# A change to a kernel

A Trainium2 kernel in raw Bass. Each change is traced through the code before it is run; then its result is given, and at the end why.

## The inputs

From the reference program:

~~~python
kernel_name = 'mk_recurrent_d2_jaxref_r4_9887a3'
~~~

The reference program's inputs, by name, type and shape:

~~~text
L0_attn_hidden_states: float32 [8, 1024, 256]
L0_attn_W_xz: float32 [256, 512]
L0_attn_W_dt: float32 [256, 256]
L0_attn_b_dt: float32 [256]
L0_attn_A_log: float32 [256, 16]
L0_attn_W_B: float32 [256, 16]
L0_attn_W_C: float32 [256, 16]
L0_attn_D_skip: float32 [256]
L0_attn_W_out: float32 [256, 256]
L0_attn_v_th: float32 [256]
L0_ffn_kernel: bfloat16 [256, 256]
L0_ffn_input_scale: float32 [1]
L0_ffn_kernel_scale: float32 [1]
L0_ffn_bias: bfloat16 [256]
L1_attn_Wq: float32 [128, 256]
L1_attn_bq: float32 [128]
L1_attn_Wk: float32 [128, 256]
L1_attn_bk: float32 [128]
L1_attn_Wv: float32 [128, 256]
L1_attn_bv: float32 [128]
L1_attn_Wa: float32 [1, 256]
L1_attn_ba: float32 [1]
L1_attn_Wb: float32 [1, 256]
L1_attn_bb: float32 [1]
L1_attn_Wg: float32 [128, 256]
L1_attn_bg: float32 [128]
L1_attn_Wo: float32 [256, 128]
L1_attn_bo: float32 [256]
L1_ffn_q_w: float32 [256, 256]
L1_ffn_q_b: float32 [256]
L1_ffn_k_w: float32 [256, 128]
L1_ffn_k_b: float32 [128]
L1_ffn_v_w: float32 [256, 128]
L1_ffn_v_b: float32 [128]
L1_ffn_o_w: float32 [256, 256]
L1_ffn_o_b: float32 [256]
L1_ffn_router_w: float32 [256, 8]
L1_ffn_router_b: float32 [8]
L1_ffn_w1: float32 [8, 256, 512]
L1_ffn_b1: float32 [8, 512]
L1_ffn_w2: float32 [8, 512, 256]
L1_ffn_b2: float32 [8, 256]
~~~

## The kernel

This version passes the check below. Parts that the changes do not touch are left out, as marked.

~~~python
from contextlib import ExitStack
import numpy as np
import concourse.bass as bass
from concourse import mybir
F32 = mybir.dt.float32
F32R = mybir.dt.float32r
BF16 = mybir.dt.bfloat16
I32 = mybir.dt.int32
U32 = mybir.dt.uint32
ALU = mybir.AluOpType
ACT = mybir.ActivationFunctionType
AX = mybir.AxisListType
B, T, D = 8, 1024, 256
N = B * T
P = 128
H = D // P
S = 16
TILE = 512
SUB = TILE // P
NT = N // TILE
NP = N // P
# ... lines 22 to 27 left out
NDEC = 7
SCRATCH = {
    "dec": ([P, NP, 7], "float32"),
    "xn0": ([N, D], "float32"), "x_t": ([H, P, N], "float32"), "z_t": ([H, P, N], "float32"),
    "dt_t": ([H, P, N], "float32"), "u_t": ([H, P, N], "float32"), "xq_t": ([H, P, N], "bfloat16"),
    "bc": ([2 * S, N], "float32"), "y_t": ([H, P, N], "float32"), "xmax": ([P, NP], "float32"),
# ... lines 34 to 44 left out
        self.sem, self.per, self.base, self.n = sem, per, 0, 0
# ... lines 46 to 79 left out
    def sb(self, name, shape, dt=F32):
        return self.ctx.enter_context(self.nc.sbuf_tensor(f"{self.phase}_{name}", shape, dt))
    def ps(self, name, shape, dt=F32):
        return self.ctx.enter_context(self.nc.psum_tensor(f"{self.phase}_{name}", shape, dt))
    def sem(self, name):
        return self.nc.alloc_semaphore(name=f"{self.phase}_{name}")
# ... lines 86 to 91 left out
def identity(nc, eng, ident, sem):
    eng.memset(ident[:], 0.0).then_inc(sem, 1)
    eng.wait_ge(sem, 1)
    eng.affine_select(out=ident[:], in_=ident[:], compare_op=ALU.not_equal, fill=1.0, base=0,
                      pattern=[[-1, P]], channel_multiplier=1).then_inc(sem, 1)
def ssm_inputs(nc, A):
    with ExitStack() as ctx:
        m = Memory(nc, ctx, "si")
        two = range(2)
        wxz, wdt, wbc = m.sb("wxz", [P, H, 2 * D]), m.sb("wdt", [P, H, D]), m.sb("wbc", [P, H, 2 * S])
        bdt, sin, rsin = m.sb("bdt", [P, H]), m.sb("sin", [P, 1]), m.sb("rsin", [P, 1])
        ident = m.sb("ident", [P, P])
# ... lines 104 to 108 left out
        xT, zT, dtT, uT = ([m.sb(f"{n}{k}", [P, H, TILE]) for k in two] for n in ("xT", "zT", "dtT", "uT"))
# ... lines 110 to 112 left out
        bc = [m.sb(f"bc{k}", [2 * S, TILE]) for k in two]
# ... lines 114 to 130 left out
        def free(eng, sems, i, par):
            if not isinstance(i, int):
                eng.wait_ge(sems[par], (i - par) * 8)
            elif i >= 2:
# ... lines 135 to 143 left out
        with nc.Block() as block:
            @block.sync
            def _(sp):
# ... lines 147 to 158 left out
                def step(i, par):
                    first, last = isinstance(i, int) and i == 0, isinstance(i, int) and i == NT - 1
                    if not last:
                        rows_out(i + 1, 1 - par, not isinstance(i, int) or i + 3 < NT)
# ... lines 163 to 167 left out
                    if not first:
                        store(i - 1, 1 - par, dt_ready, "dt_t", dtT, dt_st)
                        store(i - 1, 1 - par, u_ready, "u_t", uT, u_st)
# ... lines 171 to 181 left out
                store(NT - 1, (NT - 1) % 2, u_ready, "u_t", uT, u_st)
# ... lines 183 to 189 left out
            def _(pool):
                identity(nc, pool, ident, ident_made)
# ... lines 192 to 200 left out
                def step(i, par):
# ... lines 202 to 206 left out
                    if not isinstance(i, int) or i + 2 < NT:
# ... lines 208 to 212 left out
            def _(dve):
# ... lines 214 to 222 left out
                def normalise(i, par):
                    dve.wait_ge(rstd_ready, i + 1)
                    free(dve, xn_st, i, par)
                    if not isinstance(i, int) or i >= 2:
# ... lines 227 to 232 left out
                def maxima(i, par):
                    dve.wait_ge(xn_ready, i + 1)
                    dve.tensor_reduce(xmax[:, bass.ds(i * SUB, SUB)], xn[par][:], AX.X, ALU.max,
# ... lines 236 to 243 left out
                def dt_part(i, par):
# ... lines 245 to 250 left out
                    dve.tensor_tensor(uT[par][:], dtT[par][:], xT[par][:], ALU.mult).then_inc(u_ready, 1)
                def step(i, par):
                    first, last = isinstance(i, int) and i == 0, isinstance(i, int) and i == NT - 1
# ... lines 254 to 261 left out
                    dve.tensor_copy(bc[par][:], psD[0:2 * S, 0, :]).then_inc(bc_ready, 1)
                    if not first:
                        dt_part(i - 1, 1 - par)
                    if not isinstance(i, int) or i + 2 < NT:
# ... lines 266 to 277 left out
            def _(act):
                def front(i):
                    act.wait_ge(xT_psum, i + 1)
                    if not isinstance(i, int) or i:
                        act.wait_ge(z_psum, i)
                    act.activation(xnT[:], psT[:], ACT.Copy).then_inc(xnT_ready, 1)
                    act.activation(xb[:], psT[:], ACT.Copy).then_inc(xb_ready, 1)
                    act.wait_ge(xb_ready, i + 1)
                    if not isinstance(i, int) or i:
                        act.wait_ge(xq_ready, i)
                    act.activation(v8[:], xb[:], ACT.Copy, scale=rsin[:, 0:1]).then_inc(v8_ready, 1)
                def step(i, par):
                    if not isinstance(i, int) or i < NT - 1:
# ... lines 291 to 293 left out
                    act.activation(zT[par][:], psZ[:], ACT.Copy).then_inc(z_ready, 1)
                    act.wait_ge(dt_psum, i + 1)
                    if not isinstance(i, int) or i:
# ... lines 297 to 302 left out
                    act.activation(mag[:], mag[:], ACT.Exp, scale=-1.0).then_inc(exp_ready, 1)
# ... lines 304 to 310 left out
            def _(pe):
                def transposes(i, par):
                    pe.wait_ge(xn_ready, i + 1)
                    if not isinstance(i, int) or i:
                        pe.wait_ge(xnT_ready, i)
                        pe.wait_ge(xb_ready, i)
                    for s in range(SUB):
                        for h in range(H):
                            last = pe.transpose(psT[:, h, s * P:(s + 1) * P], xn[par][:, s, h * P:(h + 1) * P], ident[:])
# ... lines 320 to 324 left out
                def step(i, par):
                    later = not isinstance(i, int) or i > 0
# ... lines 327 to 332 left out
                    if later:
                        pe.wait_ge(vb_ready, H * i)
                    project(psD[0:2 * S, 0, :], [wbc[:, k, :] for k in range(H)], xnT).then_inc(bc_psum, 1)
                    if later:
                        pe.wait_ge(z_ready, i)
                    for h in range(H):
                        last = project(psZ[:, h, :], [wxz[:, k, D + h * P:D + (h + 1) * P] for k in range(H)], xnT)
                    last.then_inc(z_psum, 1)
                    if not isinstance(i, int) or i < NT - 1:
                        transposes(i + 1, 1 - par)
                    pe.wait_ge(bc_ready, i + 1)
                    pe.wait_ge(x_ready, i + 1)
                    for h in range(H):
                        last = project(psD[:, h, :], [wdt[:, k, h * P:(h + 1) * P] for k in range(H)], xT[par])
                    last.then_inc(dt_psum, 1)
                pe.wait_ge(ident_made, 2)
                transposes(0, 0)
                pe.wait_ge(weights, 80)
                turns(pe, step)
# ... lines 352 to 358 stand in the diff
    with ExitStack() as ctx:
        m = Memory(nc, ctx, "sc")
        two, three = range(2), range(3)
        a_log, a_neg, a_exp = m.sb("a_log", [P, H, S]), m.sb("a_neg", [P, H, S]), m.sb("a_exp", [P, H, S])
# ... lines 363 to 370 stand in the diff
        b_rows = prod[0:S, :, :].rearrange("p k t -> p (k t)")
        y = [m.sb(f"y{h}", [P, T]) for h in two]
        psI, psY = [m.ps(f"psI{k}", [P, CHUNKS, P]) for k in two], [m.ps(f"psY{h}", [P, T]) for h in two]
        consts, weights, b_loaded = m.sem("consts"), m.sem("weights"), m.sem("b_loaded")
        a_made, a_exp_made = m.sem("a_made"), m.sem("a_exp_made")
# ... lines 376 to 387 stand in the diff
                for k in two:
                    batch(turn * 2 + (k + 1), 1 - k, 2)
            batch(B - 1, 1, 3)
        def diag_count(b, n, h):
            return b * (ND * H) + (DIAG.index(n) * H + h + 1)
        def unit(name, b, h):
            return A[name].rearrange("h p (b t) -> b h p t", t=T)[b, h, :, :]
        with nc.Block() as block:
            @block.sync
            def _(sp):
                sp.dma_start(b_rows, A["bc"][0:S, :]).then_inc(b_loaded, 16)
                sp.dma_start(a_log[:], A["a_log"].rearrange("(h p) n -> p h n", p=P)).then_inc(weights, 16)
                sp.dma_start(skip[:], column(A["d_skip"])).then_inc(weights, 16)
                def load_u(b, k):
                    for h in two:
                        sp.dma_start(u[k][h][:], unit("u_t", b, h)).then_inc(u_loaded[k], 16)
                def load(b, k):
                    for h in two:
                        sp.dma_start(dt[k][h][:], unit("dt_t", b, h)).then_inc(loaded[k], 16)
                        sp.dma_start(x[k][h][:], unit("x_t", b, h)).then_inc(loaded[k], 16)
                def c_load(b, n):
                    row = A["bc"].rearrange("r (b a t) -> b r a t", a=1, t=T)[b, S + n, :, :]
                    sp.dma_start(c_row[n % ROWS][:], row.to_broadcast([P, T])).then_inc(c_loaded[n % ROWS], 16)
                def row_load(b, d):
                    row = A["bc"].rearrange("r (b a t) -> b r a t", a=1, t=T)[b, MIXED[d], :, :]
# ... lines 413 to 417 left out
                def batch(b, k, place):
                    for n in range(S):
# ... lines 420 to 426 left out
                        done = b * PER + (n + 1) * H
                        if n + ROWS < S or place < 3:
                            sp.wait_ge(prod_ready, done)
                            m.settle(sp)
                            if n + ROWS < S:
                                c_load(b, n + ROWS)
                            else:
                                c_load(b + 1, n + ROWS - S)
                        if n in MIXED:
                            d = MIXED.index(n) + 2
                            if d < NX:
                                row_load(b, d)
                            elif place < 3:
# ... lines 440 to 448 left out
                for h in two:
                    store(B - 1, h)
                sp.wait_ge(y_st, 16 * H + 16 * B * H)
            @block.gpsimd
            def _(pool):
                identity(nc, pool, ident, consts)
                def batch(b, k, place):
                    for n in range(S):
                        pool.wait_ge(c_loaded[n % ROWS], b * (S // ROWS * 16) + (n // ROWS + 1) * 16)
                        for h in two:
                            at, slot = b * PER + (n * H + h), (n * H + h) % 4
                            pool.wait_ge(state_ready, at + 1)
                            if place > 1 or n * H + h >= 8:
                                pool.wait_ge(y_added, at - 7)
                            pool.tensor_tensor(prod[:, (n * H + h) % 8, :], state[slot][:],
                                               c_row[n % ROWS][:], ALU.mult).then_inc(prod_ready, 1)
                batches(pool, batch)
            @block.scalar
# ... lines 467 to 480 stand in the diff
                            own = n * H + h
                            at, slot = b * PER + own, own % 4
                            if own == 0:
                                act.wait_ge(loaded[k], (b - k) * 32 + 64)
                            if own in (TURN + 2, TURN + 3) and place < 3:
                                turned(b + 1, 1 - k, own - (TURN + 2))
                            if place > 1 or own >= 4:
# ... lines 488 to 498 stand in the diff
                act.wait_ge(b_turned, 1)
                act.activation(b_col[:].rearrange("p c n -> p (c n)"), psI[0][:].rearrange("p c t -> p (c t)"),
# ... lines 501 to 509 stand in the diff
            def _(pe):
                def turn(b, k, h, dst):
                    for c in range(CHUNKS):
                        last = pe.transpose(dst[:, c, :], u[k][h][:, c * P:(c + 1) * P], ident[:])
                    last.then_inc(u_turned, 1)
                def scan_input(b, k, own, place):
# ... lines 516 to 528 stand in the diff
                    at = b * PER + own
                    if n == 0 and place > 1:
                        pe.wait_ge(y_ready, (b - 1) * H + (h + 1))
                    pe.wait_ge(prod_ready, at + 1)
                    for half in range(T // TILE):
                        cols = slice(half * TILE, (half + 1) * TILE)
                        last = pe.matmul(psY[h][:, cols], ident[:], prod[:, own % 8, cols], start=(n == 0), stop=(n == S - 1))
                    last.then_inc(y_added, 1)
                def batch(b, k, place):
                    for own in range(PER):
                        if own in (TURN - 1, TURN) and place < 3:
                            h = own - (TURN - 1)
                            pe.wait_ge(u_loaded[1 - k], (b + 1 - (1 - k)) * 16 + 32)
                            pe.wait_ge(state_ready, b * PER + (TURN - 1 + h))
                            turn(b + 1, 1 - k, h, psI[h])
                        if own == 0 and place > 1:
                            scan_input(b, k, 1, place)
                        elif own + 1 == PER and place < 3:
                            scan_input(b + 1, 1 - k, 0, place + 1)
                        elif H < own + 1 < PER and (own + 1) // H in DIAG:
                            scan_input(b, k, own + 1, place)
                        if own >= LAG:
                            add(b, own - LAG, place)
                        elif place > 1:
                            add(b - 1, own + PER - LAG, place - 1)
                pe.wait_ge(consts, 2)
                pe.wait_ge(b_loaded, 16)
                columns = psI[0][:].rearrange("p c t -> p (c t)")
                for c in range(NP):
                    last = pe.transpose(columns[:, c * S:(c + 1) * S], b_rows[:, c * P:(c + 1) * P], ident[0:S, 0:S])
                last.then_inc(b_turned, 1)
                pe.wait_ge(u_loaded[0], 32)
                turn(0, 0, 0, psI[1])
                pe.wait_ge(b_ready, 1)
                turn(0, 0, 1, psI[0])
                pe.wait_ge(uT_ready, 2)
                for h in two:
                    scan_input(0, 0, h, 1)
                batches(pe, batch)
                for own in range(PER - LAG, PER):
                    add(B - 1, own, 3)
            @block.vector
            def _(dve):
                def mix(b, k, own, place):
                    d, h = MIXED.index(own // H), own % H
                    dve.wait_ge(u_loaded[k], (b - k) * 16 + 32)
                    dve.wait_ge(row_loaded[d % 2], b * (NX // 2 * 16) + (d // 2 + 1) * 16)
                    dve.wait_ge(state_ready, b * PER + own - 1)
                    if own - TURN in two and place < 3:
                        dve.wait_ge(uT_ready, (b + 1) * H + (h + 1))
                    dve.tensor_tensor(psI[h][:].rearrange("p c t -> p (c t)"), u[k][h][:], b_row[d % 2][:], ALU.mult).then_inc(mixed, 1)
                def output(b, k, h):
                    dve.wait_ge(loaded[k], (b - k) * 32 + 64)
                    dve.wait_ge(y_added, (b + 1) * PER - (1 - h))
                    if not isinstance(b, int) or b > 0:
# ... lines 584 to 586 left out
                def batch(b, k, place):
                    for own in range(PER):
                        at, slot = b * PER + own, own % 4
                        n, h = own // H, own % H
                        if n in DIAG:
                            dve.wait_ge(inp_ready, diag_count(b, n, h))
                        else:
                            dve.wait_ge(mixed, b * (NX * H) + (MIXED.index(n) * H + h + 1))
                        dve.wait_ge(dec_ready, at + 1)
                        if place > 1 or own >= 4:
                            dve.wait_ge(prod_ready, at - 3)
                        dve.tensor_tensor_scan(state[slot][:], dec[slot][:], psI[h][:].rearrange("p c t -> p (c t)"), 0.0,
                                               ALU.mult, ALU.add).then_inc(state_ready, 1)
                        if (own + 1) // H in MIXED:
# ... lines 601 to 609 left out
def ssm_output(nc, A):
    with ExitStack() as ctx:
# ... lines 612 to 618 left out
        two, SETS = range(2), 4
# ... lines 620 to 648 left out
        def known(i):
            return isinstance(i, int)
        def yz_at(i, k):
            return (i - k) * (48 // SETS) + 48
        with nc.Block() as block:
# ... lines 654 to 694 left out
            def _(act):
                act.wait_ge(vbias_ready, 1)
                def spikes(i, k):
# ... lines 698 to 701 left out
                    for h in range(H):
                        act.activation(spike[k % 2][:, h, :], y[k][:, h, :], ACT.Tanh, bias=vbias[:, h:h + 1],
                                       scale=5.0).then_inc(spike_ready, 1)
                    act.activation(open_[k % 2][:], z[k][:], ACT.Tanh, scale=0.5).then_inc(open_ready, 1)
                def product(i, k):
# ... lines 707 to 709 left out
                    for c in range(SUB):
                        act.activation(g0[:, c, :], psG[k % 2][:, c, :], ACT.Copy,
                                       scale=per_tok[:, bass.ds(i * SUB + c, 1)]).then_inc(g0_ready, 1)
                def step(i, k):
# ... lines 714 to 716 left out
                    act.activation(gs[:], g1[k % 2][:], ACT.Exp, scale=-1.0).then_inc(gs_ready, 1)
# ... lines 718 to 722 left out
                    act.activation(grec[k % 2][:], glog[:], ACT.Exp, scale=-1.0).then_inc(grec_ready, 1)
# ... lines 724 to 756 left out
            def _(dve):
# ... lines 758 to 799 left out
                def joined(i, par):
# ... lines 801 to 808 left out
                    elif i >= 2:
# ... lines 810 to 837 left out
class Stages:
    def __init__(self, sem, *names):
        self.sem, self.names, self.at = sem, names, 0
# ... lines 841 to 844 left out
    def wait(self, eng, turn, name):
        eng.wait_ge(self.sem, turn * len(self.names) + (self.names.index(name) + 1))
# ... lines 847 to 850 left out
def delta_inputs(nc, A):
    WIDE = 2 * C + 2
    with ExitStack() as ctx:
        m = Memory(nc, ctx, "di")
        two = range(2)
        wraw, btok = m.sb("wraw", [P, H, 2, WIDE]), m.sb("btok", [P, 2, WIDE])
        fraw = m.sb("fraw", [P, 3, H, C])
        wt = [m.sb(f"wt{part}", [P, H, 2, WIDE], F32R) for part in two]
        wf = [m.sb(f"wf{part}", [P, 3, H, C], F32R) for part in two]
        bg, fqb, fkb, fqs = m.sb("bg", [P, 1]), m.sb("fqb", [P, 1]), m.sb("fkb", [P, 1]), m.sb("fqs", [P, 1])
        ident, half = m.sb("ident", [P, P]), m.sb("half", [P, SUB])
# ... lines 862 to 865 left out
        xT = [[m.sb(f"xT{k}{part}", [P, H, TILE], F32R) for part in two] for k in two]
# ... lines 867 to 869 left out
        qk, part = m.sb("qk", [P, 2, TILE]), [m.sb(f"part{k}", [P, 2, 2, TILE]) for k in two]
# ... lines 871 to 873 left out
        ident_made, half_made, moments_kept, moments_st = (m.sem(n) for n in ("ident", "half", "moments_kept", "moments_st"))
# ... lines 875 to 884 left out
        def free(eng, sems, per, i, par):
            if not isinstance(i, int):
                eng.wait_ge(sems[par], (i - par) * 8 * per)
            elif i >= 2:
                eng.wait_ge(sems[par], (i // 2) * 16 * per)
        def later(eng, sem, value):
            if not isinstance(value, int) or value > 0:
# ... lines 892 to 900 left out
        def has(i, ahead):
            return not isinstance(i, int) or i + ahead < NT
        with nc.Block() as block:
            @block.sync
            def _(sp):
                def load(i, par):
                    sp.dma_start(x[par][:], rows("x1", i)).then_inc(loaded[par], 16)
                def step(i, par, b):
# ... lines 909 to 924 left out
                    for n, name in enumerate(("qs", "ks")):
                        for j in range(NH // 4):
                            dst = A[name].rearrange("b j k q (s t) -> b j s q k t", t=TILE)[b, j, par, :, :, :]
                            sp.dma_start(dst, part[par][j * 32:(j + 1) * 32, :, n, :]).then_inc(part_st[par], 16)
# ... lines 929 to 960 left out
            def _(pool):
                identity(nc, pool, ident, ident_made)
# ... lines 963 to 978 left out
                def step(i, par, b):
# ... lines 980 to 983 left out
                    pool.tensor_tensor(part[par][:, 1, :, :], qk[:], part[par][:, 0, :, :], ALU.subtract).then_inc(part1_ready, 1)
# ... lines 985 to 989 left out
            def _(act):
                act.wait_ge(weights, 16 * WEIGHTS)
                act.wait_ge(padded, 2)
                act.activation(wt[0][:].rearrange("p h k w -> p (h k w)"), wraw[:].rearrange("p h k w -> p (h k w)"), ACT.Copy).then_inc(w_head, 1)
                act.activation(wf[0][:].rearrange("p f h c -> p (f h c)"), fraw[:].rearrange("p f h c -> p (f h c)"), ACT.Copy).then_inc(w_head, 1)
                act.wait_ge(fqs_ready, 1)
                def head(i, par):
                    act.wait_ge(turned, i + 1)
                    later(act, tok_psum, SUB * (i - 1))
                    act.activation(xT[par][0][:], psT[:], ACT.Copy).then_inc(x_head, 1)
# ... lines 1000 to 1008 left out
                def step(i, par, b):
# ... lines 1010 to 1014 left out
                    act.activation(qk[:, 0, :], psF[1][:], ACT.Identity, bias=fqs[:, 0:1], scale=float(HD) ** -0.5).then_inc(f_ready, 1)
# ... lines 1016 to 1021 left out
                    act.activation(part[par][:, 0, :, :].bitcast(F32R), qk[:], ACT.Copy).then_inc(part0_ready, 1)
# ... lines 1023 to 1026 left out
            def _(pe):
                pe.wait_ge(ident_made, 2)
                def turn(i, par):
                    pe.wait_ge(xn_ready, SUB * i + SUB)
                    later(pe, x_rest, i)
                    for s in range(SUB):
                        for h in range(H):
                            last = pe.transpose(psT[:, h, s * P:(s + 1) * P], xn[par][:, s, h * P:(h + 1) * P], ident[:])
# ... lines 1035 to 1066 left out
            def _(dve):
# ... lines 1068 to 1078 left out
                def normalise(i, par):
                    dve.wait_ge(rstd_ready, i + 1)
                    later(dve, turned, i - 1)
                    dve.tensor_copy(moments[:, 0, bass.ds(i * SUB, SUB)], mv[:, :, 0]).then_inc(moments_kept, 1)
                    dve.tensor_copy(moments[:, 1, bass.ds(i * SUB, SUB)], rstd[:]).then_inc(moments_kept, 1)
# ... lines 1084 to 1099 left out
                def step(i, par, b):
                    collect(i, par, 0)
                    if not isinstance(i, int) or i > 0:
# ... lines 1103 to 1125 left out
def delta_invert(nc, A):
    with ExitStack() as ctx:
        m = Memory(nc, ctx, "dv")
        TURNS = NT // 2
        ident, ones, tri, strict = (m.sb(n, [P, P]) for n in ("ident", "ones", "tri", "strict"))
# ... lines 1131 to 1135 left out
        dec = m.sb("dec", [P, NP, NDEC])
        W = [P, SUB, P]
        two = range(2)
        kd, qd, qg = ([m.sb(f"{n}{k}", W) for k in two] for n in ("kd", "qd", "qg"))
        col = [m.sb(f"col{k}", [P, SUB, NDEC]) for k in two]
        tl, df, dd, ds, dm = ([m.sb(f"{n}{k}", W) for k in two] for n in ("tl", "df", "dd", "ds", "dm"))
# ... lines 1142 to 1157 left out
        pool_f = [Stages(m.sem(f"pool_f{k}"), "ds", "dm", "nb", "x0", "nto0", "nto1", "nto2") for k in two]
# ... lines 1159 to 1163 left out
        def last_turn(at, eng, t, name):
            if not isinstance(t, int):
                at.wait(eng, t - 1, name)
            elif t:
                at.wait(eng, t - 1, name)
        def stored(eng, sem, t, per=1):
            if not isinstance(t, int) or t:
# ... lines 1171 to 1175 left out
        with nc.Block() as block:
# ... lines 1177 to 1213 left out
            def _(pool):
                pool.memset(ones[:], 1.0).then_inc(masks, 1)
                pool.memset(ident[:], 0.0).then_inc(masks, 1)
# ... lines 1217 to 1219 left out
                pool.affine_select(out=ident[:], in_=ident[:], compare_op=ALU.not_equal, fill=1.0, base=0,
                                   pattern=[[-1, P]], channel_multiplier=1).then_inc(masks, 1)
                pool.affine_select(out=tri[:], in_=ones[:], compare_op=ALU.is_ge, fill=0.0, base=0,
                                   pattern=[[1, P]], channel_multiplier=-1).then_inc(masks, 1)
                pool.affine_select(out=strict[:], in_=ones[:], compare_op=ALU.is_ge, fill=0.0, base=-1,
                                   pattern=[[1, P]], channel_multiplier=-1).then_inc(masks, 1)
                for w, t_ in zip((16, 32, 64), same):
                    view = t_[:].rearrange("p (n w) -> p n w", w=w)
                    pool.affine_select(out=view, in_=view, compare_op=ALU.is_ge, fill=0.0, base=0,
                                       pattern=[[-w, P // w], [0, w]], channel_multiplier=1).then_inc(masks, 1)
                pool.wait_ge(masks, 11)
                for w, t_ in zip((16, 32, 64), same):
                    view = t_[:].rearrange("p (n w) -> p n w", w=w)
                    pool.affine_select(out=view, in_=view, compare_op=ALU.is_ge, fill=0.0, base=w - 1,
# ... lines 1234 to 1241 left out
                pool.dma_start(A["dec"], dec[:]).then_inc(dec_st, 16)
                def front(t):
                    for par in two:
                        act_f[par].wait(pool, t, "dd")
                        last_turn(dve_f[par], pool, t, "nf")
                        pool_f[par].done(pool.tensor_tensor(ds[par][:], dd[par][:], over_chunks(strict[:]), ALU.mult), "ds")
                    for par in two:
                        pool_f[par].wait(pool, t, "ds")
                        stored(pool, front_st[par], t, FRONT_DMAS)
                        pool_f[par].done(pool.tensor_tensor(dm[par][:], ds[par][:], over_chunks(ident[:]), ALU.add), "dm")
# ... lines 1252 to 1255 left out
                    for par in two:
                        pool_f[par].wait(pool, t, "nb")
                        last_turn(dve_d[par], pool, t, "x1")
                        pool_f[par].done(pool.tensor_tensor(x0[par][:], over_chunks(ident[:]), nb[par][:], ALU.subtract), "x0")
# ... lines 1260 to 1268 left out
            def _(act):
# ... lines 1270 to 1272 left out
                act.activation(mag[:], mag[:], ACT.Exp, scale=-1.0).then_inc(pre_act, 1)
                act.activation(be[:], ab[:, :, 1], ACT.Exp, scale=-1.0).then_inc(pre_act, 1)
# ... lines 1275 to 1277 left out
                act.activation(dec[:, :, EXP_G], g[:], ACT.Exp).then_inc(pre_act, 1)
                act.activation(dec[:, :, EXP_END], gl[:], ACT.Exp).then_inc(pre_act, 1)
                act.activation(dw[:], diff[:], ACT.Exp).then_inc(pre_act, 1)
                def scaled_q(t, par):
# ... lines 1282 to 1284 left out
                    for s in range(SUB):
                        ins = act.activation(qg[par][:, s, :], qd[par][:, s, :], ACT.Copy, scale=col[par][:, s, EXP_G:EXP_G + 1])
# ... lines 1287 to 1290 left out
                def turned_q(t, par):
                    pe_f[par].wait(act, t, "qT")
                    stored(act, front_st[par], t, FRONT_DMAS)
                    act_f[par].done(act.activation(qt[par][:], psF[par][:], ACT.Copy), "qt")
                def decays(t, par):
                    dve_f[par].wait(act, t, "df")
                    last_turn(pool_f[par], act, t, "ds")
                    act_f[par].done(act.activation(dd[par][:], df[par][:], ACT.Exp), "dd")
                def turned_qg(t, par):
                    pe_f[par].wait(act, t, "qgT")
                    act_f[par].done(act.activation(qgt[par][:], psF[par][:], ACT.Copy), "qgt")
                def turned_n(t, par):
                    pe_f[par].wait(act, t, "nT")
                    last_turn(pool_f[par], act, t, "nto2")
                    act_f[par].done(act.activation(ntf[par][:], psF[par][:], ACT.Copy), "ntf")
                def kept(t, name, dst, bank):
                    for par in two:
                        pe_d[par].wait(act, t, name)
                        act_d[par].done(act.activation(dst[par][:], ps[par][bank][:], ACT.Copy), name)
# ... lines 1310 to 1338 left out
            def _(pe):
# ... lines 1340 to 1348 left out
                def turned(dst, src):
                    for s in range(SUB):
                        out = pe.transpose(dst[:, s, :], src[:, s, :], ident[:])
# ... lines 1352 to 1445 left out
            def _(dve):
# ... lines 1447 to 1455 left out
                dve.reciprocal(dec[:, :, BETA], be[:]).then_inc(pre_dve, 1)
                dve.tensor_copy(dec[:, :, LOG_A], la[:]).then_inc(pre_dve, 1)
                dve.tensor_copy(dec[:, :, LOG_G], g[:]).then_inc(pre_dve, 1)
                dve.wait_ge(pre_act, 7)
                dve.tensor_scalar(dec[:, :, NEG_EXP_G], dec[:, :, EXP_G], -1.0, None, ALU.mult).then_inc(pre_dve, 1)
                dve.wait_ge(pre_dve, 6)
                dve.tensor_tensor(dec[:, :, TO_END_BETA], dw[:], dec[:, :, BETA], ALU.mult).then_inc(pre_dve, 1)
# ... lines 1463 to 1471 left out
                def columns(t, par):
                    last_turn(act_f[par], dve, t, "qg")
                    last_turn(dve_f[par], dve, t, "nf")
                    dve_f[par].done(dve.tensor_copy(col[par][:], dec[:, bass.ds((t * 2 + par) * SUB, SUB), :]), "col")
# ... lines 1476 to 1488 left out
                def weighted(t, par):
                    pe_f[par].wait(dve, t, "gram")
                    pool_f[par].wait(dve, t, "ds")
                    parts(t, par, lambda s: dve.scalar_tensor_tensor(
                        out=nf[par][:, s, :], in0=psF[par][:, s, :], scalar=col[par][:, s, BETA:BETA + 1],
                        in1=ds[par][:, s, :], op0=ALU.mult, op1=ALU.mult), nf_own, "nf")
# ... lines 1495 to 1543 left out
def delta_chunks(nc, A):
    G = B // SUB
    Q = 2 * G
    TURNS = T // P // 2
    with ExitStack() as ctx:
        m = Memory(nc, ctx, "dc")
        W = [P, SUB, P]
        dec, wo, bo = m.sb("dec", [P, NP, NDEC]), m.sb("wo", [P, D]), m.sb("bo", [P, D])
        names = ("kd", "vd", "kt", "qt", "qgt", "inv", "dm", "gate")
        buf = {n: [m.sb(f"{n}{q}", W) for q in range(Q)] for n in names}
        state, stateT = ([m.sb(f"{n}{g}", W) for g in range(G)] for n in ("state", "stateT"))
# ... lines 1555 to 1566 left out
        def before(at, eng, turn, q, name, steps=1):
            if q >= steps:
                at[q - steps].wait(eng, turn, name)
            elif not isinstance(turn, int) or turn:
# ... lines 1571 to 1584 left out
        with nc.Block() as block:
            @block.sync
            def _(sp):
                sp.dma_start(dec[:], A["dec"]).then_inc(weights, 16)
# ... lines 1589 to 1602 left out
            def _(pool):
                for t_ in state + stateT:
# ... lines 1605 to 1611 left out
            def _(act):
                def step(turn, q, _):
# ... lines 1614 to 1616 left out
                    for s in range(SUB):
                        ins = act.activation(wd[:, s, :], psW[:, s, :], ACT.Copy, scale=col[q][:, s, TO_END_BETA:TO_END_BETA + 1])
# ... lines 1619 to 1624 left out
            def _(pe):
# ... lines 1626 to 1638 left out
                def step(turn, q, finish_last):
# ... lines 1640 to 1651 left out
                    for s in range(SUB):
                        last = pe.matmul(psO[:, s, :], state[g][:, s, :], buf["qgt"][q][:, s, :], start=(s == 0), stop=False)
# ... lines 1654 to 1666 left out
            def _(dve):
# ... lines 1668 to 1676 left out
                def scaled(q, dst, src, col_at, plus, op1=ALU.add):
# ... lines 1678 to 1680 left out
                def finish(turn, q):
# ... lines 1682 to 1684 left out
                    parts(turn, q, scaled(q, stateT[g], stateT[g], EXP_END, psWT), st_own, "st")
# ... lines 1686 to 1688 left out
                    elif not isinstance(turn, int) or turn:
                        dve.wait_ge(out_st[q + 2], turn * 16)
                    dve_at[q].done(dve.tensor_tensor(out[q % 2][:], psOut[:], over_chunks(bo[:]), ALU.add), "out")
                def step(turn, q, finish_last):
                    g = q % G
                    view = dec[:].rearrange("p (b c) f -> p b c f", b=B)
                    c = turn * 2 + q // G
                    if not isinstance(turn, int) or turn:
                        act_at[q].wait_before(dve, turn)
                        dve_at[q].wait_before(dve, turn)
                    dve_at[q].done(dve.tensor_copy(col[q][:].rearrange("p b (a f) -> p b a f", a=1),
                                                   view[:, g * SUB:(g + 1) * SUB, bass.ds(c, 1), :]), "col")
# ... lines 1701 to 1704 left out
                    parts(turn, q, scaled(q, r, psK, NEG_EXP_G, buf["vd"][q]), r_own, "r")
# ... lines 1706 to 1711 left out
                    parts(turn, q, scaled(q, am, psA, BETA, buf["dm"][q], ALU.mult), am_own, "am")
                    pe_at[q].wait(dve, turn, "s")
                    before(dve_at, dve, turn, q, "s", G)
                    parts(turn, q, scaled(q, state[g], state[g], EXP_END, psS), s_own, "s")
# ... lines 1716 to 1719 left out
def attention(nc, A):
# ... lines 1721 to 1733 left out
    TURN = 52
    HEADS, KEYED = (1, 0, 3, 2), (0, 2, 1, 3)
    SLOTS, RING = 66, 24
    at_slot = [n if n <= TURN else n + 1 for n in range(BANKS)]
    turn_entry = TURN + 1
# ... lines 1739 to 1742 left out
    with ExitStack() as ctx:
# ... lines 1744 to 1748 left out
        ident = m.sb("ident", [P, P])
# ... lines 1750 to 1770 left out
        with nc.Block() as block:
            @block.sync
            def _(sp):
# ... lines 1774 to 1781 left out
                def maxima_rows(u, j, b):
                    sp.wait_ge(act_done, u * NE + (turn_entry + 2 - NE) if not isinstance(u, int) or u else 1)
# ... lines 1784 to 1820 left out
            def _(pool):
                cleared.make(pool)
                pool.memset(ident[:], 0.0).then_inc(ident_made, 1)
                pool.wait_ge(ident_made, 1)
                pool.affine_select(out=ident[:], in_=ident[:], compare_op=ALU.not_equal, fill=1.0, base=0,
# ... lines 1826 to 1847 left out
            def _(pe):
# ... lines 1849 to 1852 left out
                def maxima(u, j, t, half):
                    h, c = tile_of(t)
                    if half == 0:
                        if t > 1:
                            pe.wait_ge(maxed, u * MT + (t - 1))
                        elif not isinstance(u, int) or u:
# ... lines 1859 to 1864 left out
                def free(u, v):
                    if v >= 3:
                        pe.wait_ge(act_done, u * NE + (v - 1))
                    elif v < 2 and (not isinstance(u, int) or u):
                        pe.wait_ge(act_done, u * NE + v)
                    elif isinstance(u, int) and not u:
                        pe.wait_ge(act_done, 1)
                def turn(u, needed):
# ... lines 1873 to 1875 left out
                    pe.transpose(psS[turn_entry % 3][:, 0:P], top2[:], ident[:]).then_inc(keyed, 1)
# ... lines 1877 to 1894 left out
                def step(u, j, b, s, last_unit, second_last):
# ... lines 1896 to 1901 left out
                    for half in range(NHALF):
# ... lines 1903 to 1906 left out
                        if n == TURN:
# ... lines 1908 to 1917 left out
                pe.transpose(psS[2][:, 0:P], top2[:], ident[:]).then_inc(keyed, 1)
# ... lines 1919 to 1922 left out
                def sequence(b, final):
                    for j in range(NQ):
                        u = b * NQ + j
                        last_unit = final and j == NQ - 1
                        for s, at, over in steps():
                            if not over:
                                step(u, j, b, s, last_unit, final and j == NQ - 2)
                            elif not last_unit:
# ... lines 1931 to 1939 left out
            def _(act):
# ... lines 1941 to 1943 left out
                def turned(u, e):
                    act.wait_ge(keyed, u * NE + (e + 2))
                    act.activation(topT[:], psS[turn_entry % 3][:, 0:P], ACT.Copy).then_inc(act_done, 1)
                def exponentials(u, j, v):
# ... lines 1948 to 1950 left out
                    elif v < RING and v - RING + SLOTS in bank_at:
                        act.wait_ge(summed, u * GROUPS + (bank_at[v - RING + SLOTS] // QUAD + 1))
                    act.activation(probs[:, slot(j, v), :], psS[v % 3][:], ACT.Exp).then_inc(act_done, 1)
                def collect(u, half):
                    act.wait_ge(summed, u * GROUPS + (GROUPS + KC * (half + 1)))
                    act.wait_ge(sums_st[half], u * QUAD * 16 + 16)
                    act.activation(sums[half][:], psV[:], ACT.Copy).then_inc(sums_ready, 1)
# ... lines 1958 to 1972 left out
                act.activation(topT[:], psS[2][:, 0:P], ACT.Copy).then_inc(act_done, 1)
# ... lines 1974 to 1978 left out
            def _(dve):
# ... lines 1980 to 1988 left out
                def minus_max(u, j):
                    dve.wait_ge(maxed, u * MT + MT)
                    if not isinstance(u, int):
                        dve.wait_ge(act_done, u * NE + (turn_entry + 2 - 2 * NE))
                    elif u:
# ... lines 1994 to 2009 left out
        last = pe.matmul(out, a, b, start=start and n == 0, stop=stop and n == len(parts) - 1)
    return last
def route(nc, A, K):
    with ExitStack() as ctx:
        m = Memory(nc, ctx, "er")
        two = range(2)
        wo, rw, rb = m.sb("wo", [P, D]), m.sb("rw", [P, H, E]), m.sb("rb", [P, E])
        ob, b1 = m.sb("ob", [P, H]), m.sb("b1", [P, E, FT])
        ident, before, ones = m.sb("ident", [P, P]), m.sb("before", [P, P]), m.sb("ones", [P, P])
# ... lines 2019 to 2028 left out
        R = [P, CB, E]
        lg, ex, pick0, pick1, mask, place = (m.sb(n, R) for n in ("lg", "ex", "pick0", "pick1", "mask", "place"))
        top = m.sb("top", [P, NP, E])
        index, indexf = m.sb("index", R, U32), m.sb("indexf", R)
# ... lines 2033 to 2048 left out
        biased, ex_ready, own, ranked = m.sem("biased"), m.sem("ex_ready"), m.sem("own"), m.sem("ranked")
# ... lines 2050 to 2068 left out
        with nc.Block() as block:
# ... lines 2070 to 2140 left out
            def _(act):
                def tile(i):
                    act.wait_ge(turned, i + 1)
                    act.activation(rows[:, i * SUB:(i + 1) * SUB, 0:P], psT[i % 2][:], ACT.Copy).then_inc(rows_ready, 1)
                def fold(e):
                    act.wait_ge(folded, e + 1)
                    act.activation(K.w1[0][:, e, :], psW[e % 2][:], ACT.Copy).then_inc(head1, 1)
                    act.wait_ge(raw_loaded[e % 2], 32 * (e // 2 + 1))
                    act.activation(flat(K.w2[0][:, e, :, :]), flat(raw2[e % 2][:]), ACT.Copy).then_inc(head2, 1)
# ... lines 2150 to 2154 left out
                act.activation(foT[:], psA[:, 0:H, :], ACT.Copy).then_inc(act_fo, 1)
                act.wait_ge(pe_wr, 1)
                act.activation(wr[:], psA[:, 2, 0:E], ACT.Copy).then_inc(act_wr, 1)
# ... lines 2158 to 2215 left out
            def _(dve):
                step = Chain(own, 0)
                def then(ins):
# ... lines 2219 to 2316 left out
def compute(nc, A, K):
    with ExitStack() as ctx:
        m = Memory(nc, ctx, "ex")
        two = range(2)
# ... lines 2321 to 2323 left out
        ident = m.sb("ident", [P, P])
# ... lines 2325 to 2351 left out
        with nc.Block() as block:
# ... lines 2353 to 2386 left out
            def _(act):
                def expert(i):
                    return act.value_load(K.tile_expert[0:1, bass.ds(i, 1)], min_val=0, max_val=E - 1)
                def turn_head(i, par):
                    act.wait_ge(turned, i + 1)
                    later(act, hid_psum, FT * (i - 1))
                    act.activation(xT[par][0][:], psT[:].rearrange("p s t -> p (s t)"), ACT.Copy).then_inc(x_head, 1)
                def hidden(i, par):
# ... lines 2395 to 2397 left out
                    for f in range(FT):
                        act.wait_ge(hid_psum, FT * i + (f + 1))
                        act.activation(whole[par][:, f, :], psH[f][:], ACT.Gelu,
                                       bias=K.b1[:, bass.ds(e * FT + f, 1)]).then_inc(hid_ready, 1)
# ... lines 2402 to 2451 left out
            def _(dve):
                def expert(i):
                    return dve.value_load(K.tile_expert[0:1, bass.ds(i, 1)], min_val=0, max_val=E - 1)
                def front(i, par):
                    e = expert(i)
                    later(dve, hid_psum, FT * (i - 1))
                    for part in two:
                        src = K.w1[part][:].rearrange("p e f -> p (e f)")[:, bass.ds(e * FF, FF)]
                        dve.tensor_copy(w1[par][part][:], src.bitcast(F32)).then_inc(w1_ready, 1)
# ... lines 2461 to 2505 left out
def combine(nc, A, K):
    BUFS = 3
    with ExitStack() as ctx:
        m = Memory(nc, ctx, "ec")
        two, bufs = range(2), range(BUFS)
# ... lines 2511 to 2514 left out
        part = m.sb("part", [P, SUB, D])
        moments, shift_ready = m.sem("moments"), m.sem("shift")
        x_loaded, s_loaded, y_loaded = ([m.sem(f"{n}_loaded{k}") for k in bufs] for n in ("x", "s", "y"))
        xn_ready, part_ready, gin_ready, th_ready, half1, res_ready = (
            m.sem(n) for n in ("xn_ready", "part", "gin", "th", "half1", "res"))
# ... lines 2520 to 2522 left out
        with nc.Block() as block:
# ... lines 2524 to 2554 left out
            def _(act):
                def normalise(i):
# ... lines 2557 to 2559 left out
                    for s in range(SUB):
                        c = i * SUB + s
                        act.activation(xn[i % 2][:, s, :], x1[i % BUFS][:, s, :], ACT.Identity, bias=shift[:, c:c + 1],
                                       scale=known[:, 1, c:c + 1]).then_inc(xn_ready, 1)
# ... lines 2564 to 2566 left out
                for i in range(NT):
# ... lines 2568 to 2570 left out
                    act.activation(th[i % 2][:], gin[i % 2][:], ACT.Tanh, scale=0.5).then_inc(th_ready, 1)
# ... lines 2572 to 2574 left out
            def _(dve):
                def joined(i):
# ... lines 2577 to 2587 left out
                    for s in range(SUB):
                        c = i * SUB + s
                        dve.wait_ge(part_ready, SUB * i + s + 1)
                        dve.scalar_tensor_tensor(out=gin[i % 2][:, s, :], in0=y[k][:, 1, s, :], scalar=K.share[:, 1, c:c + 1],
                                                 in1=part[:, s, :], op0=ALU.mult, op1=ALU.add).then_inc(gin_ready, 1)
# ... lines 2593 to 2632 left out
        two = range(2)
# ... lines 2634 to 2686 left out
~~~

## The check

Each version is built for the chip and then run in the instruction-level simulator with its race detector on. The run must end, and the outputs must be finite and agree with the reference within bounds. A version can fail by a data race, a semaphore race, a deadlock, NaN or inf, wrong values, a read of memory that it has not written, or a refusal by the build. The simulator fills memory that was never written with NaN and refuses most reads of bytes that still belong to an earlier tile.

## Change 1, to the kernel above

~~~diff
--- before.py
+++ after.py
@@ -352,7 +352,7 @@
 def ssm_scan(nc, A):
     CHUNKS = T // P
     ROWS = 4
-    MIXED = tuple(range(1, S, 2))
+    MIXED = (2, 6, 10, 14)
     DIAG = tuple(n for n in range(S) if n not in MIXED)
     ND, NX = len(DIAG), len(MIXED)
     LAG = 3
@@ -363,8 +363,8 @@
         skip, ident = m.sb("skip", [P, H]), m.sb("ident", [P, P])
         b_col, b_row = m.sb("b_col", [P, NP, S]), [m.sb(f"b_row{k}", [P, T]) for k in two]
         dt, u, x = ([[m.sb(f"{n}{k}{h}", [P, T]) for h in two] for k in two] for n in ("dt", "u", "x"))
-        uT = [[m.sb(f"uT{k}{h}", [P, CHUNKS, P]) for h in two] for k in two]
-        diag = [m.sb(f"diag{k}", [P, CHUNKS, P]) for k in two]
+        uT = [m.sb(f"uT{k}", [P, CHUNKS, H, P]) for k in two]
+        scaled = [m.sb(f"scaled{k}", [P, CHUNKS, H, P]) for k in two]
         c_row = [m.sb(f"c_row{k}", [P, T]) for k in range(ROWS)]
         dec, state = ([m.sb(f"{n}{k}", [P, T]) for k in range(4)] for n in ("dec", "state"))
         prod = m.sb("prod", [P, 8, T])
@@ -376,12 +376,12 @@
         u_loaded, loaded = ([m.sem(f"{n}loaded{k}") for k in two] for n in ("u_", ""))
         c_loaded = [m.sem(f"c_loaded{k}") for k in range(ROWS)]
         b_turned, b_ready, u_turned, uT_ready = m.sem("b_turned"), m.sem("b_ready"), m.sem("u_turned"), m.sem("uT_ready")
-        diag_ready, dec_ready, inp_ready, state_ready = m.sem("diag"), m.sem("dec"), m.sem("inp"), m.sem("state")
+        scaled_ready, dec_ready, inp_ready, state_ready = m.sem("scaled"), m.sem("dec"), m.sem("inp"), m.sem("state")
         prod_ready, y_added, y_ready = m.sem("prod"), m.sem("y_added"), m.sem("y_ready")
         y_st, mixed = m.sem("y_st"), m.sem("mixed")
         row_loaded = [m.sem(f"row_loaded{k}") for k in two]
         PER = S * H
-        TURN = MIXED[3] * H
+        TURN = MIXED[2] * H
         def batches(eng, batch):
             batch(0, 0, 1)
             with eng.Fori(0, (B - 2) // 2) as turn:
@@ -467,14 +467,16 @@
             def _(act):
                 def turned(b, k, h):
                     act.wait_ge(u_turned, b * H + (h + 1))
-                    act.activation(uT[k][h][:], psI[1 - h][:] if isinstance(b, int) and b == 0 else psI[h][:],
+                    act.activation(uT[k][:, :, h, :], psI[1 - h][:] if isinstance(b, int) and b == 0 else psI[h][:],
                                    ACT.Copy).then_inc(uT_ready, 1)
-                def fill(b, n, part):
+                def fill(b, k, n, part):
                     if part == 0 and (not isinstance(b, int) or b > 0 or DIAG.index(n) >= 2):
                         act.wait_ge(inp_ready, diag_count(b, n, 1) - 2 * H)
+                    if DIAG.index(n) == 0:
+                        act.wait_ge(uT_ready, b * H + H)
                     for c in range(4 * part, 4 * part + 4):
-                        act.activation(diag[DIAG.index(n) % 2][:, c, :], ident[:], ACT.Copy,
-                                       scale=b_col[:, bass.ds(b * CHUNKS + c, 1), n]).then_inc(diag_ready, 1)
+                        act.activation(scaled[DIAG.index(n) % 2][:, c, :, :], uT[k][:, c, :, :], ACT.Copy,
+                                       scale=b_col[:, bass.ds(b * CHUNKS + c, 1), n]).then_inc(scaled_ready, 1)
                 def batch(b, k, place):
                     for n in range(S):
                         for h in two:
@@ -488,11 +490,11 @@
                                 act.wait_ge(state_ready, at - 3)
                             act.activation(dec[slot][:], dt[k][h][:], ACT.Exp, scale=a_exp[:, h, n:n + 1]).then_inc(dec_ready, 1)
                             if n in DIAG:
-                                then = n + 1 if n + 1 in DIAG else n + 2
-                                if then < S:
-                                    fill(b, then, h)
+                                order = DIAG.index(n) + 1
+                                if order < ND:
+                                    fill(b, k, DIAG[order], h)
                                 elif place < 3:
-                                    fill(b + 1, then - S, h)
+                                    fill(b + 1, 1 - k, DIAG[0], h)
                 act.wait_ge(weights, 32)
                 act.activation(a_neg[:], a_log[:], ACT.Exp).then_inc(a_exp_made, 1)
                 act.wait_ge(consts, 2)
@@ -501,9 +503,9 @@
                                ACT.Copy).then_inc(b_ready, 1)
                 turned(0, 0, 0)
                 act.wait_ge(b_ready, 1)
-                for h in two:
-                    fill(0, 0, h)
                 turned(0, 0, 1)
+                for part in two:
+                    fill(0, 0, 0, part)
                 act.wait_ge(a_made, 1)
                 batches(act, batch)
             @block.tensor
@@ -516,13 +518,13 @@
                     n, h = own // H, own % H
                     at = b * PER + own
                     order = DIAG.index(n)
-                    pe.wait_ge(diag_ready, (b * ND + (order + 1)) * CHUNKS)
+                    pe.wait_ge(scaled_ready, (b * ND + (order + 1)) * CHUNKS)
                     if own < 2:
                         pe.wait_ge(uT_ready, b * H + (h + 1))
                     if n or place > 1:
                         pe.wait_ge(state_ready, at - 1)
                     for c in range(CHUNKS):
-                        last = pe.matmul(psI[h][:, c, :], uT[k][h][:, c, :], diag[order % 2][:, c, :], start=True, stop=True)
+                        last = pe.transpose(psI[h][:, c, :], scaled[order % 2][:, c, h, :], ident[:])
                     last.then_inc(inp_ready, 1)
                 def add(b, own, place):
                     n, h = own // H, own % H
~~~

### Trace

1. The diff, in order.
   - `MIXED` becomes (2, 6, 10, 14). `DIAG` then has 12 entries, so ND=12 and NX=4.
   - `uT` becomes two [P, 8, 2, 128] buffers, and `diag` becomes `scaled`, two [P, 8, 2, 128] buffers.
   - `diag_ready` is renamed `scaled_ready`; `TURN` becomes `MIXED[2] * H` = 20.
   - ACT: `turned` writes `uT[k][:, :, h, :]`. `fill` takes k, waits on `uT_ready` at order 0, and multiplies uT by a `b_col` column. The successor rule becomes `order`. The prologue does both `turned` calls before the fills.
   - PE: `scan_input` transposes `scaled` into `psI[h]` instead of doing a matmul with a diagonal.

2. Values. `DIAG` = (0,1,3,4,5,7,8,9,11,12,13,15), H = 256//128 = 2, PER = 32. `uT[k][t,c,h,p]` holds u at token t, and the scale `b_col[t, b*8+c, n]` is one value per partition t. The transpose then gives u·B at [p, t], the same product as the diagonal matmul. The output piece is [128,128] F32 from an F32 SBUF input and an F32 identity, the form `turn` already uses. It is legal.

3. Space. `uT` stays at 16 KiB. `scaled` is 2·8·2·128·4 = 16384 B against 8192 B before. The visible sum is roughly dt/u/x 48, uT 16, scaled 16, c_row 16, dec and state 32, prod 32, y 8, b_row 8, b_col 4 and ident 0.5 KiB, near 181 KiB. The Trainium skill's SBUF page gives about 208 KiB usable, so it fits.

4. Prologue. PE does `turn(0, 0, 0, psI[1])`, then after `b_ready` 1 does `turn(0, 0, 1, psI[0])`. ACT does `turned` 0, waits `b_ready`, does `turned` 1 (`uT_ready` = 2), then `fill(0, 0, 0, part)` waits `uT_ready` ≥ 2. The same-engine read after write is covered by that wait. `scaled_ready` reaches 8 after both parts of four pieces. PE `scan_input` for own 0 and 1 waits `scaled_ready` ≥ 8 and issues both, so `inp_ready` = 2. No cycle here.

5. Reuse of `scaled`. Is slot order%2 free before refilling? Part 0 waits `diag_count(b, n, 1) - 2 * H`. For order 2 this is 6−4 = 2, both transposes of order 0. For batch b+1 order 0 it is (b+1)·24−2, order 10 of batch b. ND=12 is even, so slots alternate across batches. As thresholds these are right, provided every transpose is issued.

6. Turn window. PE at own 19 waits `state_ready` base+19 (scan 18 has read `psI[0]`) and turns h=0. At own 20 it waits base+20 and turns h=1. ACT copies at own 22 and 23, and DVE `mix` for own 20 and 21 waits on `uT_ready`. ACT reaches own 22 needing only `state_ready` base+18 from own 21, so `mix` for own 20 can be served. ACT's `turned` at own 23 needs scan 19, whose input and dec do not depend on it. This closes.

7. Coverage of the transposes: is `scan_input` issued once for each own whose n is in `DIAG`? The PE lines are:
   - `if own == 0 and place > 1: scan_input(b, k, 1, place)`
   - `elif own + 1 == PER and place < 3`, for own 0 of the next batch
   - `elif H < own + 1 < PER and (own + 1) // H in DIAG: scan_input(b, k, own + 1, place)`

   In the passing version n=1 was mixed, so own 2 and 3 never needed this branch. Now n=1 is in `DIAG`. At PE own=1, own+1 = 2 and the test `2 < 2` is false. The transpose for own 2 is never issued. At PE own=2, own+1 = 3 passes, and 3//2 = 1 is in `DIAG`, so own 3 is issued.

8. Following batch 0 from there. PE own 0 and 1 issue nothing. PE own 2 issues `scan_input(3)`: `scaled_ready` ≥ 16 comes from ACT fills at own 0 and 1, and `state_ready` ≥ 2 comes from scans 0 and 1. It writes `psI[1]` and `inp_ready` becomes 3.
   - DVE own 2 waits `diag_count(0, 1, 0)` = 0+(1·2+0+1) = 3. The transpose of own 3 satisfies it. Scan 2 reads `psI[0]`, still holding own 0's input: stale but written and ordered, so neither NaN nor a race. `state_ready` = 3.
   - DVE own 3 waits `diag_count(0, 1, 1)` = 4. The value is 3.

9. Can any later increment reach 4? Only PE's `scan_input` increments `inp_ready`. PE own 3: own+1 = 4, n=2, mixed; it does `add` 0, served by `prod_ready` 1. PE own 4: own+1 = 5, n=2, mixed; it does `add` 1, also served. PE own 5: own+1 = 6, n=3, in `DIAG`, so `scan_input(6)` waits `state_ready` ≥ at−1 = 5. `state_ready` is 3 and DVE stands at own 3 needing `inp_ready` 4, which only this transpose could give. That is a cycle between PE and DVE.

10. Could something outside break it? `state_ready` is incremented by the DVE scan, printed in full with its wait, and no other printed line increments it. The left-out lines 601 to 609 begin under `if (own + 1) // H in MIXED`, after the scan, so the first of them is first entered after scan 3. ACT can go ahead only until own 7, where it waits `state_ready` at−3 = 4. Pool stops after product 2. Neither adds to `inp_ready`.

11. Does anything fail earlier? Until the stall PE writes `psI[1]` only after scan 1 is done, and DVE reads `psI[0]` with no PE write behind it. ACT's fill of order 2 at own 2 waits `inp_ready` ≥ 2, the real completion of order 0. `inp_ready` has a single incrementing engine, so no semaphore race appears. The stale input in scan 2 would give wrong values, but the kernel never ends to show them.

12. Weighing: the missing transpose of own 2 is certain on every schedule, and it stops batch 0 in the scan with DVE at `inp_ready` 4 and PE at `state_ready` 5. The forecast is a deadlock.

Verdict before the run: it deadlocks (chance of passing: 2 in 100).

### Result

The version deadlocked.

~~~text
DeadlockException: Deadlock detected!
simulate(): machine quiescent with 42 timeline(s) still parked — deadlock:
  core 0 I-1256: parked on SemWait { wait: SyncWait { sync_type: semaphore, id: 122, ant_name: Some("sc_prod"), wait_mode: sem_ge_imm, wait_value: Some(4), wait_reg: None }, receive_overhead_ns: 0 }
  core 0 I-1792: parked on SemWait { wait: SyncWait { sync_type: semaphore, id: 121, ant_name: Some("sc_state"), wait_mode: sem_ge_imm, wait_value: Some(4), wait_reg: None }, receive_overhead_ns: 35 }
  core 0 I-2468: parked on SemWait { wait: SyncWait { sync_type: semaphore, id: 120, ant_name: Some("sc_inp"), wait_mode: sem_ge_imm, wait_value: Some(4), wait_reg: None }, receive_overhead_ns: 8 }
[cut]
~~~

## Trying a fix

Step 7 found it: own 2 lacks its transpose. Of the message, sc_inp 4 is DVE's wait from step 8; sc_state 4 fits ACT or Pool, sc_prod 4 the sync engine's n=1 wait. PE's wait from step 9 is not shown; the message is cut. The lower bound must admit own+1 = H.

~~~diff
--- before.py
+++ after.py
@@ -548,5 +548,5 @@
                         elif own + 1 == PER and place < 3:
                             scan_input(b + 1, 1 - k, 0, place + 1)
-                        elif H < own + 1 < PER and (own + 1) // H in DIAG:
+                        elif H <= own + 1 < PER and (own + 1) // H in DIAG:
                             scan_input(b, k, own + 1, place)
                         if own >= LAG:
~~~

PE own 1 now issues own 2 after scan 0, so `inp_ready` counts 24 per batch as `diag_count` assumes. Own 0 and 1 are still issued once: the first batch stays excluded at own 0. No space changes. The risk is a second fault in left-out lines: where `output` sits against `y_ready`, or a load placed for the old `MIXED`. The printed counts close, including the turn window, so passing is likely. Chance of passing: 81 in 100.

The patched version passed the check.

The pass confirms that issuing own 2's transpose ends the stall, and the risks over left-out lines did not show; the patched version was not run on a chip. The patch cures the fault and gives up nothing of the change. Two readings went too far. "`sc_state` 4 fits ACT or Pool": ACT never gets to that wait, so it fits Pool alone. "sc_inp 4 is DVE's wait" is not settled by the line shown, which names no engine: DVE stands at that wait, but ACT's `fill` at own 6 waits for 4 too.

## Why change 1 failed

The deciding rule comes from the code: each `DIAG` unit must add exactly one `inp_ready` increment, because `diag_count` is computed from that order and cannot tell which unit's transpose raised the count. In the passing kernel n=1 was mixed, so the strict `H <` dropped nothing. These are real semaphore waits in the program, so a chip would hang too (not run).

The trace in hindsight. Step 7 decided the case, and steps 8 and 9 hold.

Step 10 is false in "ACT can go ahead only until own 7, where it waits `state_ready` at−3 = 4". At own 6 (n=3) ACT calls `fill` for n=4, whose part 0 waits `diag_count` 8 − 4 = 4 on `inp_ready`, held at 3, so ACT stops there.

Step 11 is false in "PE writes `psI[1]` only after scan 1 is done": the prologue's `turn(0, 0, 0, psI[1])` and own 1's transpose write it before scan 1. The stall is unaffected.

Step 10 also leaned on the guard over left-out lines. The result settles that they add nothing to break the cycle. The patched version's pass settles the doubts on space and buffer reuse for the checker.

To carry over. When a change alters which indices take a path such as `DIAG`, list every unit and check that the issuing loop's boundary tests, here `H < own + 1`, issue each exactly once, including the first one after the prologue.
